# A change to a kernel

A Trainium2 kernel in Tile. Each change is traced through the code before it is run; then its result is given, and at the end why.

## The inputs

From the reference program:

~~~python
kernel_name = 'mk_sandwich_d2_jaxref_r8_0720e9'
~~~

The reference program's inputs, by name, type and shape:

~~~text
L0_attn_h: float32 [2, 512, 256]
L0_attn_wq: float32 [2048, 256]
L0_attn_bq: float32 [2048]
L0_attn_wk: float32 [2048, 256]
L0_attn_bk: float32 [2048]
L0_attn_wv: float32 [2048, 256]
L0_attn_bv: float32 [2048]
L0_attn_wo: float32 [256, 2048]
L0_attn_bo: float32 [256]
L0_attn_ln_g: float32 [256]
L0_attn_ln_b: float32 [256]
L0_ffn_gate_W_packed: int32 [2048, 128]
L0_ffn_gate_scales: float32 [2048, 8]
L0_ffn_up_W_packed: int32 [2048, 128]
L0_ffn_up_scales: float32 [2048, 8]
L0_ffn_down_W_packed: int32 [256, 1024]
L0_ffn_down_scales: float32 [256, 64]
L1_attn_W_qkv: float32 [768, 256]
L1_attn_W_out: float32 [256, 256]
L1_ffn_lut: float32 [16]
L1_ffn_gate_idx: int32 [688, 256]
L1_ffn_up_idx: int32 [688, 256]
L1_ffn_down_idx: int32 [256, 688]
~~~

## The kernel

This version passes the check below.

~~~python
import math
from collections import deque
from contextlib import ExitStack
import concourse.bass as bass
import concourse.tile as tile
from concourse import mybir
from concourse._compat import with_exitstack
from concourse.masks import make_identity
F32 = mybir.dt.float32
I32 = mybir.dt.int32
F8 = mybir.dt.float8e4
U8 = mybir.dt.uint8
SIGN = 0x80808080 - (1 << 32)
REST3 = 0x1C1C1C1C
AF = mybir.ActivationFunctionType
ALU = mybir.AluOpType
P = 128
B = 2
S = 512
D = 256
NT = S // P
NK = D // P
NH = 16
HG = 2
NG = NH // HG
DK = 128
MLP = 2048
UNIT = 512
NU = MLP // UNIT
HT = 2
TU = HT * P
NUNIT = B * NT // HT
INTER = 688
NO = -(-INTER // P)
EPS = 1e-5
EPS_LIN = 1e-9
NEG = -1e30
WARM = 21
REST = INTER - (NO - 1) * P
@with_exitstack
def sandwich_kernel(
    ctx: ExitStack,
    tc: tile.TileContext,
    x: bass.AP,
    wq: bass.AP,
    wk: bass.AP,
    wv: bass.AP,
    wo: bass.AP,
    cols: bass.AP,
    bo: bass.AP,
    cos: bass.AP,
    sin: bass.AP,
    gate_p: bass.AP,
    gate_s: bass.AP,
    up_p: bass.AP,
    up_s: bass.AP,
    down_p: bass.AP,
    down_s: bass.AP,
    wqkv: bass.AP,
    wout: bass.AP,
    lut: bass.AP,
    gate_i: bass.AP,
    up_i: bass.AP,
    down_i: bass.AP,
    out: bass.AP,
):
    nc = tc.nc
    ctx.enter_context(tc.manual_schedule())
    const = ctx.enter_context(tc.tile_pool(name="const", bufs=1))
    acts = ctx.enter_context(tc.tile_pool(name="acts", bufs=4))
    small = ctx.enter_context(tc.tile_pool(name="small", bufs=6))
    fw = ctx.enter_context(tc.tile_pool(name="fw", bufs=1))
    w1 = ctx.enter_context(tc.tile_pool(name="w1", bufs=1))
    fh = ctx.enter_context(tc.tile_pool(name="fh", bufs=2))
    psum = ctx.enter_context(tc.tile_pool(name="psum", bufs=2, space=bass.MemoryType.PSUM))
    def bank(tag):
        return psum.tile([P, 512], F32, tag=tag, name=f"ps_{tag}")
    now = [0.0]
    chains = []
    behind = deque()
    def begin(chain, delay=0.0):
        chains.append([now[0] + delay, chain])
    def poll():
        while True:
            due = [c for c in chains if c[0] <= now[0]]
            if not due:
                return
            c = min(due, key=lambda c: c[0])
            wait = next(c[1], None)
            if wait is None:
                chains.remove(c)
            else:
                c[0] = now[0] + wait
    def catch_up():
        if behind:
            behind.popleft()()
    def finish_chains():
        while chains:
            now[0] = max(now[0], min(c[0] for c in chains))
            poll()
    def matmul(out, lhsT, rhs, start, stop, **more):
        nc.tensor.matmul(out, lhsT=lhsT, rhs=rhs, start=start, stop=stop, **more)
        now[0] += (rhs.shape[-1] / 0.6 + 5) / 1e3
    def transpose(out, in_):
        nc.tensor.transpose(out, in_, ident)
        now[0] += 0.11
    x0 = [const.tile([P, NT, D], F32, name=f"x0_{b}") for b in range(B)]
    for t in range(NT):
        nc.sync.dma_start(out=x0[0][:, t, :], in_=x[0][t * P : (t + 1) * P, :])
    cols_sb = const.tile([P, 3 * NH + 2 * NK], F32, name="cols_sb")
    nc.scalar.dma_start(out=cols_sb, in_=cols)
    cos_sb = const.tile([P, S], F32, name="cos_sb")
    sin_sb = const.tile([P, S], F32, name="sin_sb")
    bo_sb = const.tile([P, D], F32, name="bo_sb")
    lut_sb = const.tile([P, 16], F32, name="lut_sb")
    def col(kind, i):
        at = {"q": 0, "k": NH, "v": 2 * NH, "g": 3 * NH, "b": 3 * NH + NK}[kind] + i
        return cols_sb[:, at : at + 1]
    mhalf = const.tile([P, NT], F32, name="mhalf")
    nc.gpsimd.memset(mhalf, -0.5)
    ident = const.tile([P, P], F32, name="ident")
    make_identity(nc, ident)
    mask = const.tile([P, S], F32, name="mask")
    def half(t, u):
        return t[:, HT * (u % 2) : HT * (u % 2) + HT, :]
    xs = [half(x0[u // 2], u) for u in range(NUNIT)]
    def stats(y, eps):
        st = small.tile([P, 6], F32, tag="st", name="st")
        mv = small.tile([P, 2], F32, tag="mv", name="mv")
        nc.vector.bn_stats(st, y)
        nc.vector.bn_aggr(mv, st)
        ve = small.tile([P, 1], F32, tag="ve", name="ve")
        nc.gpsimd.tensor_scalar(ve, mv[:, 1:2], eps, None, ALU.add)
        rstd = small.tile([P, 1], F32, tag="rstd", name="rstd")
        nc.gpsimd.tensor_tensor(rstd, ve, mhalf[:, :1], ALU.pow)
        shift = small.tile([P, 1], F32, tag="shift", name="shift")
        nc.gpsimd.tensor_scalar(shift, mv[:, 0:1], rstd, -1.0, ALU.mult, ALU.mult)
        return rstd, shift
    def add_scaled(x, y, rstd):
        nc.vector.scalar_tensor_tensor(x, y, rstd, x, ALU.mult, ALU.add)
    def norms(u, y, stage, to, eps=EPS, strided=False):
        x = [xs[u][:, j, :] for j in range(HT)]
        first = [stats(t, eps) for t in y]
        yield 1.7
        second = []
        for j in range(HT):
            add_scaled(x[j], y[j], first[j][0])
            second.append(stats(x[j], EPS))
        yield 2.4
        n = acts.tile([P, HT, D], F32, tag="ln", name=f"ln{stage}_{u}")
        for j in range(HT):
            rstd, shift = second[j]
            nc.scalar.activation(n[:, j, :], x[j], AF.Identity, bias=shift, scale=rstd)
        yield 1.3
        pt = bank("t")
        for kc in range(NK):
            for j in range(HT):
                part = n[:, j, kc::NK] if strided else n[:, j, kc * P : (kc + 1) * P]
                transpose(pt[:, kc * TU + j * P : kc * TU + (j + 1) * P], part)
        nc.scalar.copy(to.rearrange("p k t -> p (k t)"), pt)
        for j in range(HT):
            nc.scalar.activation(x[j], x[j], AF.Identity, bias=first[j][1])
        yield 0.6
    FULL = NO - 1
    wg = w1.tile([P, NK, FULL * P + 64 + REST], F32, name="wg")
    wu = w1.tile([P, NK, FULL * P], F32, name="wu")
    wd = w1.tile([P, NO, D], F32, name="wd")
    terms = deque()
    def look_up_in(scratch, pieces):
        n = [to.shape[-1] for _, to in pieces]
        ix = [scratch[:, 3 + j % 2, : n[j]].bitcast(I32) for j in range(len(pieces))]
        def fetch(j):
            if j < len(pieces):
                nc.sync.dma_start(out=ix[j], in_=pieces[j][0])
        fetch(0)
        def term(j, i):
            if i == 2:
                fetch(j + 1)
            to = pieces[j][1]
            e = to if i == 0 else scratch[:, i % 3, : n[j]]
            nc.vector.tensor_scalar(
                e, ix[j], float(i), lut_sb[:, i : i + 1], ALU.is_equal, ALU.mult
            )
            if i:
                nc.gpsimd.tensor_add(to, to, e)
        terms.extend(lambda j=j, i=i: term(j, i) for j in range(len(pieces)) for i in range(16))
    def look_up(n):
        for _ in range(min(n, len(terms))):
            terms.popleft()()
    wg_u, wu_u, wd_u = [], [], []
    xT1 = [None] * NUNIT
    with ExitStack() as at:
        wp = at.enter_context(tc.tile_pool(name="wp", bufs=2))
        vp = at.enter_context(tc.tile_pool(name="vp", bufs=2))
        qk = at.enter_context(tc.tile_pool(name="qk", bufs=2))
        pr = at.enter_context(tc.tile_pool(name="pr", bufs=2))
        ac = at.enter_context(tc.tile_pool(name="ac", bufs=1))
        dq = at.enter_context(tc.tile_pool(name="dq", bufs=1))
        wts = {}
        def load(name, gg):
            if gg >= B * NG:
                return
            src = {"q": wq, "k": wk, "v": wv, "o": wo}[name]
            shape = [P, HG, D] if name == "o" else [P, NK, HG * DK]
            wts[name, gg] = wp.tile(shape, F32, tag=f"w{name}", name=f"w{name}_{gg}")
            nc.sync.dma_start(out=wts[name, gg], in_=src[gg % NG])
        load("q", 0)
        load("k", 0)
        nc.sync.dma_start(out=cos_sb, in_=cos)
        nc.sync.dma_start(out=sin_sb, in_=sin)
        load("v", 0)
        load("v", 1)
        nc.sync.dma_start(out=lut_sb, in_=lut.to_broadcast([P, 16]))
        load("q", 1)
        load("k", 1)
        load("o", 0)
        nc.sync.dma_start(out=bo_sb, in_=bo.to_broadcast([P, D]))
        nc.sync.dma_start(out=x0[1], in_=x[1].rearrange("(t p) d -> p t d", p=P))
        warm = bank("o")
        for _ in range(WARM):
            nc.tensor.matmul(warm[:, :P], lhsT=ident, rhs=ident, start=True, stop=True)
        xT0 = [ac.tile([P, NK, S], F32, name=f"xT0_{b}") for b in range(B)]
        accs = [ac.tile([P, NT, D], F32, name=f"h_{b}") for b in range(B)]
        def first_norms(b, wait):
            n = [
                acts.tile([P, HT, D], F32, tag="ln", name=f"n0_{b}_{j}") for j in range(NT // HT)
            ]
            st = small.tile([P, NT, 6], F32, tag="st0", name="st0", bufs=2)
            mv = small.tile([P, NT, 2], F32, tag="mv0", name="mv0", bufs=2)
            ve = small.tile([P, 2, NT], F32, tag="ve0", name="ve0", bufs=2)
            rstd = small.tile([P, 2, NT], F32, tag="rstd0", name="rstd0", bufs=2)
            shift = small.tile([P, 2, NT], F32, tag="shift0", name="shift0", bufs=2)
            def factors(k, ts, scale, more):
                nc.vector.tensor_scalar(
                    ve[:, k, ts], mv[:, ts, 1], scale, more, ALU.mult, ALU.add
                )
                nc.gpsimd.tensor_tensor(rstd[:, k, ts], ve[:, k, ts], mhalf[:, ts], ALU.pow)
            def shifted(k, ts):
                nc.vector.scalar_tensor_tensor(
                    shift[:, k, ts], mv[:, ts, 0], -1.0, rstd[:, k, ts], ALU.mult, ALU.mult
                )
            def norm(k, t, to):
                nc.scalar.activation(
                    to,
                    x0[b][:, t, :],
                    AF.Identity,
                    bias=shift[:, k, t : t + 1],
                    scale=rstd[:, k, t : t + 1],
                )
            def finished(t):
                shifted(0, slice(t, t + 1))
                norm(0, t, n[t // HT][:, t % HT, :])
            for t in range(NT):
                nc.vector.bn_stats(st[:, t, :], x0[b][:, t, :])
                nc.vector.bn_aggr(mv[:, t, :], st[:, t, :])
                factors(0, slice(t, t + 1), 1.0 + EPS, EPS * EPS)
                if t:
                    finished(t - 1)
                if wait:
                    yield wait
            finished(NT - 1)
            if wait:
                yield 2 * wait
            for kc in range(NK):
                pt = bank("t")
                for t in range(NT):
                    transpose(
                        pt[:, t * P : (t + 1) * P], n[t // HT][:, t % HT, kc * P : (kc + 1) * P]
                    )
                if wait or kc == 0:
                    nc.scalar.activation(
                        xT0[b][:, kc, :], pt, AF.Identity, bias=col("b", kc), scale=col("g", kc)
                    )
                else:
                    nc.vector.tensor_scalar(
                        xT0[b][:, kc, :], pt, col("g", kc), col("b", kc), ALU.mult, ALU.add
                    )
                if wait:
                    yield wait
            yield 30.0
            every = slice(0, NT)
            factors(1, every, 1.0, EPS)
            yield 2.0
            shifted(1, every)
            yield 2.0
            h = accs[b]
            for t in range(NT):
                norm(1, t, h[:, t, :])
                nc.gpsimd.tensor_add(h[:, t, :], h[:, t, :], bo_sb)
                yield 3.0
        first = first_norms(0, 0.0)
        begin(first, next(first))
        nc.gpsimd.memset(mask, 0.0)
        nc.gpsimd.affine_select(
            out=mask,
            in_=mask,
            compare_op=ALU.is_ge,
            fill=NEG,
            base=S - P,
            pattern=[[-1, S]],
            channel_multiplier=1,
        )
        def dequantised(packed, scales, u, name, w):
            cs = slice(u * UNIT, (u + 1) * UNIT)
            pk = dq.tile([P, UNIT], I32, tag="pk", name=f"pk_{name}{u}")
            nc.sync.dma_start(out=pk, in_=packed[:, cs])
            sc = dq.tile([P, UNIT], F32, tag="sc", name=f"sc_{name}{u}")
            nc.sync.dma_start(
                out=sc, in_=scales[:, cs].unsqueeze(1).to_broadcast([8, P // 8, UNIT])
            )
            p8 = dq.tile([P, UNIT], U8, tag="p8", name="p8")
            c8 = dq.tile([P, 2, UNIT], U8, tag="c8", name="c8")
            t8 = dq.tile([P, UNIT], U8, tag="t8", name="t8")
            two, t = p8.bitcast(I32), t8.bitcast(I32)
            low, high = c8[:, 0, :].bitcast(I32), c8[:, 1, :].bitcast(I32)
            def bits():
                nc.vector.tensor_scalar(
                    t, two, 4, SIGN, ALU.logical_shift_left, ALU.bitwise_and
                )
                nc.vector.tensor_scalar(
                    low, two, 2, REST3, ALU.logical_shift_left, ALU.bitwise_and
                )
                nc.vector.tensor_tensor(low, low, t, ALU.bitwise_or)
                nc.vector.tensor_scalar(
                    high, two, 2, REST3, ALU.logical_shift_right, ALU.bitwise_and
                )
                nc.vector.scalar_tensor_tensor(
                    high, two, SIGN, high, ALU.bitwise_and, ALU.bitwise_or
                )
            def values():
                nc.vector.scalar_tensor_tensor(
                    w,
                    c8.bitcast(F8),
                    64.0,
                    sc.unsqueeze(1).to_broadcast([P, 2, UNIT]),
                    ALU.mult,
                    ALU.mult,
                )
            behind.extend([lambda: nc.scalar.copy(p8, pk), bits, values])
        jobs = deque()
        for u in range(NU):
            for src, sc, name, to in ((gate_p, gate_s, "g", wg_u), (up_p, up_s, "u", wu_u)):
                w = fw.tile([P, 2, UNIT], F32, name=f"w{name}{u}")
                jobs.append((src, sc, u, name, w))
                to.append(w)
        for u in range(NU):
            w = fw.tile([P, 2, UNIT], F32, name=f"wd{u}")
            jobs.append((down_p, down_s, u, "d", w))
            wd_u.append(w)
        scratch = fh.tile([P, 5, wg.shape[-1]], F32, tag="hT", name="scratch", bufs=1)
        pieces = [(src[:, kc, :], w[:, kc, :]) for w, src in ((wg, gate_i), (wu, up_i)) for kc in range(NK)]
        pieces += [
            tuple(t[:, o : o + 2, :].rearrange("p o d -> p (o d)") for t in (down_i, wd))
            for o in range(0, NO, 2)
        ]
        look_up_in(scratch, pieces)
        p_at = [0, 128, 384, 768]
        t_at = {0: 0, 1: 512, 3: 896, 2: 1024}
        scale = 1.0 / math.sqrt(DK)
        NS = B * NH
        qT, kT, vs, pT, ps_p, yb = {}, {}, {}, {}, {}, {}
        sums = {}
        def project(kind, i):
            b, h = divmod(i, NH)
            gg, hh = divmod(i, HG)
            w = wts[kind, gg]
            ps = bank("mm")
            for kc in range(NK):
                matmul(
                    ps, w[:, kc, hh * DK : (hh + 1) * DK], xT0[b][:, kc, :], kc == 0, kc == NK - 1
                )
            bias = col(kind, h)
            a = qk.tile([P, S], F32, tag="ra", name="ra")
            r = qk.tile([P, S], F32, tag="rr", name="rr")
            to = qk.tile([P, S], F32, tag=f"T{kind}", name=f"{kind}T")
            lo, hi = slice(0, 64), slice(64, 128)
            nc.vector.scalar_tensor_tensor(a, ps, bias, cos_sb, ALU.add, ALU.mult)
            nc.vector.scalar_tensor_tensor(
                r[lo], ps[hi], bias[hi], sin_sb[hi], ALU.add, ALU.mult
            )
            nc.vector.scalar_tensor_tensor(
                r[hi], ps[lo], bias[lo], sin_sb[lo], ALU.add, ALU.mult
            )
            nc.gpsimd.tensor_add(to, a, r)
            (qT if kind == "q" else kT)[i] = to
        def values(gg, pair, tag="mm"):
            b = gg // NG
            if pair == 0:
                vs[gg] = vp.tile([P, NT, HG * DK], F32, tag="v", name=f"v_{gg}")
            ps = bank(tag)
            for j in range(2):
                t = 2 * pair + j
                for kc in range(NK):
                    matmul(
                        ps[:, j * TU : (j + 1) * TU],
                        xT0[b][:, kc, t * P : (t + 1) * P],
                        wts["v", gg][:, kc, :],
                        kc == 0,
                        kc == NK - 1,
                    )
            nc.scalar.copy(vs[gg][:, 2 * pair : 2 * pair + 2, :].rearrange("p t d -> p (t d)"), ps)
        def scores(i, it, ps):
            p, mn = ps_p[i]
            n = (it + 1) * P
            nc.vector.tensor_tensor_reduce(
                out=p[:, p_at[it] : p_at[it] + n],
                in0=ps,
                in1=mask[:, S - n :],
                scale=-scale,
                scalar=3e38,
                op0=ALU.add,
                op1=ALU.min,
                accum_out=mn[:, it : it + 1],
            )
        def score_matmul(i, it, ps):
            n = (it + 1) * P
            matmul(ps, qT[i][:, it * P : n], kT[i][:, :n], True, True)
        def exps(i, it):
            p, mn = ps_p[i]
            pi = p[:, p_at[it] : p_at[it] + (it + 1) * P]
            nc.scalar.activation(
                pi,
                pi,
                AF.Exp,
                bias=mn[:, it : it + 1],
                scale=-1.0,
                accum_out=sums[i][:, it : it + 1],
            )
        def transposed_p(i, jts):
            p, _ = ps_p[i]
            if 0 in jts:
                pT[i] = pr.tile([P, 1280], F32, tag="pT", name="pT", bufs=1)
            pt = bank("t")
            n = 0
            for jt in jts:
                for it in range(jt, NT):
                    transpose(
                        pt[:, n : n + P], p[:, p_at[it] + jt * P : p_at[it] + (jt + 1) * P]
                    )
                    n += P
            nc.scalar.copy(pT[i][:, t_at[jts[0]] : t_at[jts[0]] + n], pt[:, :n])
        oT = {}
        def attended(i):
            gg, hh = divmod(i, HG)
            po = bank("t")
            for jt in range(NT):
                n = S - jt * P
                matmul(
                    po[:, jt * P :],
                    vs[gg][:, jt, hh * DK : (hh + 1) * DK],
                    pT[i][:, t_at[jt] : t_at[jt] + n],
                    jt == 0,
                    jt == NT - 1,
                )
            oT[i] = vp.tile([P, S], F32, tag="oT", name="oT")
            nc.scalar.activation(oT[i], po, AF.Identity, bias=col("v", i % NH))
        def projected_out(i):
            b, h = divmod(i, NH)
            gg, hh = divmod(i, HG)
            if h == 0:
                yb[b] = [bank("o") for _ in range(NT // 2)]
            for t in range(NT):
                matmul(
                    yb[b][t // 2][:, (t % 2) * D : (t % 2 + 1) * D],
                    oT[i][:, t * P : (t + 1) * P],
                    wts["o", gg][:, hh, :],
                    h == 0 and t % 2 == 0,
                    h == NH - 1,
                    skip_group_check=True,
                )
        def attention_sums(b):
            for t2 in range(NT // 2):
                acc = accs[b][:, 2 * t2 : 2 * t2 + 2, :].rearrange("p t d -> p (t d)")
                nc.vector.tensor_add(acc, acc, yb[b][t2])
        def after_attention(b):
            yield 0.5
            for u in (2 * b, 2 * b + 1):
                xT1[u] = acts.tile([P, NK, TU], F32, tag="xT1", name=f"xT1_{u}")
                y = [half(accs[b], u)[:, j, :] for j in range(HT)]
                yield from norms(u, y, 1, xT1[u], strided=True)
        hT1 = {}
        def ffn_hidden(u):
            if u % 2 == 0:
                hT1[u] = fh.tile([P, MLP // P, TU], F32, tag="hT", name=f"hT_{u}", bufs=1)
            else:
                hT1[u] = late["lw"].tile([P, MLP // P, TU], F32, tag="hTb", name=f"hT_{u}")
            nc_u = UNIT // P
            for c2 in range(0, MLP // P, 2):
                pg, pu = bank("mm"), bank("s")
                for ps, ws in ((pg, wg_u), (pu, wu_u)):
                    if ps is pu:
                        yield
                    for j in range(2):
                        q, r = divmod(c2 + j, nc_u)
                        for kc in range(NK):
                            matmul(
                                ps[:, j * TU : (j + 1) * TU],
                                ws[q][:, kc, r * P : (r + 1) * P],
                                xT1[u][:, kc, :],
                                kc == 0,
                                kc == NK - 1,
                            )
                ge = fh.tile([P, 2 * TU], F32, tag="ge", name="ge")
                nc.scalar.activation(ge, pg, AF.Gelu_apprx_tanh)
                nc.vector.tensor_mul(
                    hT1[u][:, c2 : c2 + 2, :].rearrange("p c t -> p (c t)"), ge, pu
                )
                yield
        def ffn_out(u):
            po = bank("o")
            for t in range(HT):
                for c in range(MLP // P):
                    jc, nib = divmod(c, 2)
                    matmul(
                        po[:, t * D : (t + 1) * D],
                        hT1[u][:, c, t * P : (t + 1) * P],
                        wd_u[jc // 2][:, nib, (jc % 2) * D : (jc % 2 + 1) * D],
                        c == 0,
                        c == MLP // P - 1,
                    )
                    if c % 4 == 3 and (t, c) != (HT - 1, MLP // P - 1):
                        yield
            begin(after_ffn(u, po))
            yield
        def after_ffn(u, po):
            xT2[u] = late["lp"].tile([P, NK, TU], F32, tag="xT2", name=f"xT2_{u}", bufs=1)
            yield from norms(u, [po[:, j * D : (j + 1) * D] for j in range(HT)], 2, xT2[u])
            yield from linear_attention(u)
        xT2, late = {}, {}
        def slot(i):
            b, h = divmod(i, NH)
            g2, odd = divmod(i, HG)
            if odd == 0:
                load("v", g2 + 2)
            else:
                load("o", (i + 1) // 2)
                load("q", (i + 3) // 2)
                load("k", (i + 3) // 2)
            if i == NH + 1:
                attention_sums(0)
                begin(after_attention(0))
            now_in, last, done = i < NS, i > 0, not (jobs or behind)
            if now_in:
                ps_p[i] = (
                    pr.tile([P, 1280], F32, tag="p", name="p"),
                    small.tile([P, NT], F32, tag="mn", name="mn"),
                )
                sums[i] = small.tile([P, NT], F32, tag="sm", name="sm")
                s3 = bank("s")
                score_matmul(i, 3, s3)
                scores(i, 3, s3)
                s2 = bank("s")
                score_matmul(i, 2, s2[:, :384])
                score_matmul(i, 0, s2[:, 384:])
                scores(i, 2, s2[:, :384])
                exps(i, 3)
                scores(i, 0, s2[:, 384:])
            if last:
                transposed_p(i - 1, (0,))
            if now_in:
                s1 = bank("s")
                score_matmul(i, 1, s1[:, :256])
                scores(i, 1, s1[:, :256])
                exps(i, 2)
                exps(i, 0)
            if last:
                transposed_p(i - 1, (1, 3))
            if now_in:
                exps(i, 1)
            catch_up()
            look_up(0 if i == 0 else 3 if done else 2)
            if i + 1 == NS:
                next(main)
                next(main)
            if i + 1 < NS:
                project("q", i + 1)
            if jobs and i % 2 == 0 and i >= 2:
                dequantised(*jobs.popleft())
            if last:
                transposed_p(i - 1, (2,))
            if now_in:
                rs = small.tile([P, NT], F32, tag="rs", name="rs")
                nc.vector.reciprocal(rs, sums[i])
            if i + 1 < NS:
                project("k", i + 1)
            elif now_in:
                next(main)
                next(main)
            if now_in:
                p, _ = ps_p[i]
                for it in range(NT):
                    pi = p[:, p_at[it] : p_at[it] + (it + 1) * P]
                    nc.scalar.mul(pi, pi, rs[:, it : it + 1])
            if not now_in:
                next(main)
                next(main)
            if last:
                attended(i - 1)
            poll()
            if i == 0:
                values(1, 0, "t")
                values(1, 1, "t")
            elif 1 < i < NS - HG:
                values(i // 2 + 1, odd)
            if i >= NS - 2:
                assert not terms
                next(main)
                next(main)
            if last:
                projected_out(i - 1)
            poll()
            if i < NS - 2:
                look_up(1 if odd and not done else 2)
            catch_up()
        project("q", 0)
        project("k", 0)
        values(0, 0, "t")
        values(0, 1, "t")
        begin(first_norms(1, 6.0), 60.0)
        main = ffn_hidden(0)
        for i in range(NS + 1):
            slot(i)
        attention_sums(1)
        begin(after_attention(1))
    lw = late["lw"] = ctx.enter_context(tc.tile_pool(name="lw", bufs=1))
    lp = late["lp"] = ctx.enter_context(tc.tile_pool(name="lp", bufs=2))
    gp = ctx.enter_context(tc.tile_pool(name="gp", bufs=2))
    ones = lw.tile([P, TU], F32, name="ones")
    nc.gpsimd.memset(ones, 1.0)
    wqkv_sb = lw.tile([P, NK, 3 * D], F32, name="wqkv_sb")
    nc.sync.dma_start(out=wqkv_sb, in_=wqkv)
    wout_sb = lw.tile([P, NK, D], F32, name="wout_sb")
    nc.sync.dma_start(out=wout_sb, in_=wout)
    carry = {}
    def linear_attention(u):
        def flat(t):
            return t.rearrange("p k t -> p (k t)")
        def project(part, tag):
            ps = bank(tag)
            for ch in range(NK):
                for kc in range(NK):
                    matmul(
                        ps[:, ch * TU : (ch + 1) * TU],
                        wqkv_sb[:, kc, part * D + ch * P : part * D + (ch + 1) * P],
                        xT2[u][:, kc, :],
                        kc == 0,
                        kc == NK - 1,
                    )
            return ps
        def of(name, bufs=1):
            return lp.tile([P, NK, TU], F32, tag=name, name=f"{name}_{u}", bufs=bufs)
        k, q, v, ek, eq = of("k"), of("q"), of("v"), of("ek"), of("eq")
        for part, e, f in ((1, ek, k), (0, eq, q)):
            ps = project(part, "mm")
            nc.scalar.activation(flat(e), ps, AF.Relu, scale=-1.0)
            nc.scalar.activation(flat(f), ps, AF.Relu)
            yield 1.7
        ps = project(2, "s")
        nc.scalar.copy(flat(v), ps)
        for e, f in ((ek, k), (eq, q)):
            nc.scalar.activation(e, e, AF.Exp, scale=-1.0)
        for e, f in ((ek, k), (eq, q)):
            nc.vector.tensor_scalar(e, e, -1.0, 1.0, ALU.add, ALU.add)
            nc.gpsimd.tensor_add(f, f, e)
        yield 4.0
        ks, kvs, den, lT = of("ks", 2), of("kvs", 2), of("den"), of("lT")
        def running_sum(to, of_):
            for ch in range(NK):
                before = carry[to is kvs, u - 1][:, ch, TU - 1 :] if u % 2 else 0.0
                nc.vector.tensor_tensor_scan(
                    to[:, ch, :], ones, of_[:, ch, :], before, ALU.mult, ALU.add
                )
            carry[to is kvs, u] = to
        running_sum(ks, k)
        yield 1.7
        nc.vector.tensor_mul(den, q, ks)
        nc.vector.tensor_scalar(den, den, EPS_LIN, None, ALU.add)
        nc.vector.tensor_mul(v, k, v)
        yield 1.7
        running_sum(kvs, v)
        nc.gpsimd.tensor_mul(v, q, kvs)
        yield 1.7
        for ch in range(NK):
            nc.vector.reciprocal(den[:, ch, :], den[:, ch, :])
            nc.gpsimd.tensor_mul(lT[:, ch, :], v[:, ch, :], den[:, ch, :])
            yield 1.9
        yield 2.0
        po = bank("o")
        for t in range(HT):
            for ch in range(NK):
                matmul(
                    po[:, t * D : (t + 1) * D],
                    lT[:, ch, t * P : (t + 1) * P],
                    wout_sb[:, ch, :],
                    ch == 0,
                    ch == NK - 1,
                )
        yield 0.5
        t = gp.tile([P, NK, TU], F32, tag="xT3", name=f"xT3_{u}", bufs=4)
        yield from norms(u, [po[:, j * D : (j + 1) * D] for j in range(HT)], 3, t, 16 * EPS)
        xT3[u] = t
    xT3 = {}
    hT2 = [lw.tile([P, NO, TU], F32, name=f"hT2_{j}") for j in range(2)]
    for t in hT2:
        nc.gpsimd.memset(t[:, FULL, :], 0.0)
    def silu_hidden(u):
        hT = hT2[u % 2]
        def product(ps, at, w, cols):
            for kc in range(NK):
                matmul(
                    ps[: cols.stop - cols.start, at : at + TU],
                    w[:, kc, cols],
                    xT3[u][:, kc, :],
                    kc == 0,
                    kc == NK - 1,
                )
        for o in range(0, NO, 2):
            pg, pu = bank("mm"), bank("s")
            for j in range(2):
                at = j * TU
                if o + j < FULL:
                    product(pg, at, wg, slice((o + j) * P, (o + j + 1) * P))
                    product(pu, at, wu, slice((o + j) * P, (o + j + 1) * P))
                    if j == 0:
                        yield
                else:
                    product(pg, at, wg, slice(FULL * P, FULL * P + 64 + REST))
            si = gp.tile([P, 2 * TU], F32, tag="si", name="si")
            if o + 1 < FULL:
                nc.scalar.activation(si, pg, AF.Silu)
                nc.vector.tensor_mul(hT[:, o : o + 2, :].rearrange("p c t -> p (c t)"), si, pu)
            else:
                nc.scalar.activation(si[:, :TU], pg[:, :TU], AF.Silu)
                nc.vector.tensor_mul(hT[:, o, :], si[:, :TU], pu[:, :TU])
                nc.scalar.activation(si[:REST, TU:], pg[:REST, TU:], AF.Silu)
                nc.vector.tensor_mul(
                    hT[:REST, o + 1, :], si[:REST, TU:], pg[64 : 64 + REST, TU:]
                )
            yield
    def silu_out(u):
        for t in range(HT):
            po = bank("o")[:, :D]
            for o in range(NO):
                matmul(po, hT2[u % 2][:, o, t * P : (t + 1) * P], wd[:, o, :], o == 0, o == NO - 1)
            begin(written(u, t, po))
            yield
    def written(u, j, y):
        x = xs[u][:, j, :]
        rstd, shift = stats(y, EPS)
        yield 1.7
        add_scaled(x, y, rstd)
        nc.vector.tensor_scalar(x, x, shift, None, ALU.add)
        row = ((u % 2) * HT + j) * P
        nc.sync.dma_start(out=out[u // 2][row : row + P], in_=x)
    def run(work, steps=99):
        for _, _ in zip(range(steps), work):
            poll()
    hidden = main
    for u in range(NUNIT):
        run(hidden)
        if u + 1 < NUNIT:
            hidden = ffn_hidden(u + 1)
            run(hidden, 2)
        run(ffn_out(u))
    hidden = None
    for u in range(NUNIT):
        while u not in xT3:
            now[0] = max(now[0], min(c[0] for c in chains))
            poll()
        run(hidden or silu_hidden(u))
        hidden = silu_hidden(u + 1) if u + 1 in xT3 else None
        if hidden:
            run(hidden, 2)
        run(silu_out(u))
    finish_chains()
def _layout(i):
    import numpy as np
    i = {k: np.asarray(v) for k, v in i.items()}
    a0, f0, a1, f1 = "L0_attn_", "L0_ffn_", "L1_attn_", "L1_ffn_"
    def by_group(w):
        return w.reshape(NG, HG * DK, NK, P).transpose(0, 3, 2, 1)
    def by_head(v):
        return v.reshape(-1, P).T
    def by_parity(w):
        return w.reshape(MLP // 256, P, 2, -1).transpose(3, 0, 2, 1).reshape(-1, MLP)
    def contracted(w):
        return w.reshape(w.shape[0], -1, P).transpose(2, 1, 0)
    theta = (1.0 / 10000.0 ** (np.arange(0, DK, 2, dtype=np.float32) / np.float32(DK))).astype(np.float32)
    freqs = np.arange(S, dtype=np.float32)[None, :] * theta[:, None]
    cos = np.cos(freqs).astype(np.float32)
    sin = np.sin(freqs).astype(np.float32)
    gate_idx, up_idx, down_idx = (i[f1 + f"{n}_idx"] for n in ("gate", "up", "down"))
    full = (NO - 1) * P
    gap = np.zeros((64 - REST, D), gate_idx.dtype)
    gate_idx = np.concatenate([gate_idx, gap, up_idx[full:]])
    down_idx = np.pad(down_idx, ((0, 0), (0, NO * P - INTER)), constant_values=16)
    named = {
        "x": i[a0 + "h"],
        "wq": by_group(i[a0 + "wq"]),
        "wk": by_group(i[a0 + "wk"]),
        "wv": by_group(i[a0 + "wv"]),
        "wo": i[a0 + "wo"].reshape(D, NG, HG, DK).transpose(1, 3, 2, 0),
        "cols": np.concatenate([by_head(i[a0 + n]) for n in ("bq", "bk", "bv", "ln_g", "ln_b")], axis=1),
        "bo": i[a0 + "bo"][None, :],
        "cos": np.concatenate([cos, cos]),
        "sin": np.concatenate([sin, -sin]),
        "gate_p": by_parity(i[f0 + "gate_W_packed"]),
        "gate_s": by_parity(i[f0 + "gate_scales"]),
        "up_p": by_parity(i[f0 + "up_W_packed"]),
        "up_s": by_parity(i[f0 + "up_scales"]),
        "down_p": contracted(i[f0 + "down_W_packed"]).reshape(P, -1),
        "down_s": i[f0 + "down_scales"].reshape(D, 8, 8).transpose(2, 1, 0).reshape(8, -1),
        "wqkv": contracted(i[a1 + "W_qkv"]),
        "wout": contracted(i[a1 + "W_out"]),
        "lut": i[f1 + "lut"][None, :],
        "gate_i": contracted(gate_idx),
        "up_i": contracted(up_idx[:full]),
        "down_i": contracted(down_idx),
    }
    return {k: np.ascontiguousarray(v) for k, v in named.items()}
def kernel(**inputs):
    import concourse.bacc as bacc
    from concourse.bass_utils import run_bass_kernel_spmd
    nc = bacc.Bacc("TRN2", target_bir_lowering=False, num_devices=1)
    arrays, args = {}, {}
    for name, a in _layout(inputs).items():
        arrays[f"in_{name}"] = a
        args[name] = nc.dram_tensor(
            f"in_{name}", a.shape, mybir.dt.from_np(a.dtype), kind="ExternalInput"
        ).ap()
    args["out"] = nc.dram_tensor("out_0", (B, S, D), F32, kind="ExternalOutput").ap()
    with tile.TileContext(nc) as tc:
        sandwich_kernel(tc, **args)
    r = run_bass_kernel_spmd(nc, [arrays], core_ids=[0])
    return r.results[0]["out_0"]
~~~

## The check

Each version is built for the chip and then run in the instruction-level simulator with its race detector on. The run must end, and the outputs must be finite and agree with the reference within bounds. A version can fail by a data race, a semaphore race, a deadlock, NaN or inf, wrong values, a read of memory that it has not written, or a refusal by the build. The simulator fills memory that was never written with NaN and refuses most reads of bytes that still belong to an earlier tile. Tile gives a tile its slot at its first write; tiles of one tag take their slots in the order in which the code first writes them, while other ready work may be reordered; a deadlock over slots is found when the kernel is built.

## Change 1, to the kernel above

~~~diff
--- before.py
+++ after.py
@@ -36,6 +36,7 @@
 EPS_LIN = 1e-9
 NEG = -1e30
 WARM = 21
+EARLY = 3
 REST = INTER - (NO - 1) * P
 @with_exitstack
 def sandwich_kernel(
@@ -100,7 +101,7 @@
             poll()
     def matmul(out, lhsT, rhs, start, stop, **more):
         nc.tensor.matmul(out, lhsT=lhsT, rhs=rhs, start=start, stop=stop, **more)
-        now[0] += (rhs.shape[-1] / 0.6 + 5) / 1e3
+        now[0] += (math.prod(rhs.shape[1:]) / 0.6 + 5) / 1e3
     def transpose(out, in_):
         nc.tensor.transpose(out, in_, ident)
         now[0] += 0.11
@@ -220,7 +221,11 @@
         for _ in range(WARM):
             nc.tensor.matmul(warm[:, :P], lhsT=ident, rhs=ident, start=True, stop=True)
         xT0 = [ac.tile([P, NK, S], F32, name=f"xT0_{b}") for b in range(B)]
-        accs = [ac.tile([P, NT, D], F32, name=f"h_{b}") for b in range(B)]
+        def in_order(b, kc):
+            return xT0[b][:, kc, :].rearrange("p (t a j) -> p t j a", t=NT, j=4)
+        acc = ac.tile([P, NT, D], F32, name="h")
+        turned = ac.tile([P, 4, 13, 32], F32, name="turned")
+        holder = [None]
         def first_norms(b, wait):
             n = [
                 acts.tile([P, HT, D], F32, tag="ln", name=f"n0_{b}_{j}") for j in range(NT // HT)
@@ -267,29 +272,33 @@
                     transpose(
                         pt[:, t * P : (t + 1) * P], n[t // HT][:, t % HT, kc * P : (kc + 1) * P]
                     )
+                to, of_ = in_order(b, kc), pt.rearrange("p (t j a) -> p t j a", t=NT, j=4)
                 if wait or kc == 0:
                     nc.scalar.activation(
-                        xT0[b][:, kc, :], pt, AF.Identity, bias=col("b", kc), scale=col("g", kc)
+                        to, of_, AF.Identity, bias=col("b", kc), scale=col("g", kc)
                     )
                 else:
                     nc.vector.tensor_scalar(
-                        xT0[b][:, kc, :], pt, col("g", kc), col("b", kc), ALU.mult, ALU.add
+                        to, of_, col("g", kc), col("b", kc), ALU.mult, ALU.add
                     )
                 if wait:
                     yield wait
             yield 30.0
+            while holder[0] is not None:
+                yield 4.0
+            holder[0] = b
             every = slice(0, NT)
             factors(1, every, 1.0, EPS)
             yield 2.0
             shifted(1, every)
             yield 2.0
-            h = accs[b]
             for t in range(NT):
-                norm(1, t, h[:, t, :])
-                nc.gpsimd.tensor_add(h[:, t, :], h[:, t, :], bo_sb)
+                norm(1, t, acc[:, t, :])
+                nc.gpsimd.tensor_add(acc[:, t, :], acc[:, t, :], bo_sb)
                 yield 3.0
         first = first_norms(0, 0.0)
         begin(first, next(first))
+        nc.gpsimd.memset(turned, 0.0)
         nc.gpsimd.memset(mask, 0.0)
         nc.gpsimd.affine_select(
             out=mask,
@@ -353,9 +362,8 @@
             tuple(t[:, o : o + 2, :].rearrange("p o d -> p (o d)") for t in (down_i, wd))
             for o in range(0, NO, 2)
         ]
-        look_up_in(scratch, pieces)
+        look_up_in(scratch, pieces[:EARLY])
         p_at = [0, 128, 384, 768]
-        t_at = {0: 0, 1: 512, 3: 896, 2: 1024}
         scale = 1.0 / math.sqrt(DK)
         NS = B * NH
         qT, kT, vs, pT, ps_p, yb = {}, {}, {}, {}, {}, {}
@@ -367,7 +375,7 @@
             ps = bank("mm")
             for kc in range(NK):
                 matmul(
-                    ps, w[:, kc, hh * DK : (hh + 1) * DK], xT0[b][:, kc, :], kc == 0, kc == NK - 1
+                    ps, w[:, kc, hh * DK : (hh + 1) * DK], in_order(b, kc), kc == 0, kc == NK - 1
                 )
             bias = col(kind, h)
             a = qk.tile([P, S], F32, tag="ra", name="ra")
@@ -426,29 +434,29 @@
                 scale=-1.0,
                 accum_out=sums[i][:, it : it + 1],
             )
-        def transposed_p(i, jts):
-            p, _ = ps_p[i]
-            if 0 in jts:
-                pT[i] = pr.tile([P, 1280], F32, tag="pT", name="pT", bufs=1)
-            pt = bank("t")
-            n = 0
-            for jt in jts:
-                for it in range(jt, NT):
-                    transpose(
-                        pt[:, n : n + P], p[:, p_at[it] + jt * P : p_at[it] + (jt + 1) * P]
-                    )
-                    n += P
-            nc.scalar.copy(pT[i][:, t_at[jts[0]] : t_at[jts[0]] + n], pt[:, :n])
+        def turned_p(i):
+            p, _ = ps_p.pop(i)
+            for it in reversed(range(NT)):
+                n = it + 1
+                nc.vector.transpose(
+                    turned[:, :, 3 * it : 3 * it + n, :].rearrange("p j t b -> p t j b"),
+                    p[:, p_at[it] : p_at[it] + n * P].rearrange("p (t j a) -> p t j a", t=n, j=4),
+                )
+            pT[i] = pr.tile([P, 4, 13, 32], F32, tag="pT", name="pT", bufs=1)
+            for j in range(4):
+                nc.sync.dma_start(
+                    out=pT[i][:, j].rearrange("p t b -> p (t b)"),
+                    in_=turned[32 * j : 32 * j + 32].rearrange("a j t b -> a j (t b)"),
+                )
         oT = {}
         def attended(i):
             gg, hh = divmod(i, HG)
             po = bank("t")
             for jt in range(NT):
-                n = S - jt * P
                 matmul(
                     po[:, jt * P :],
                     vs[gg][:, jt, hh * DK : (hh + 1) * DK],
-                    pT[i][:, t_at[jt] : t_at[jt] + n],
+                    pT[i][:, :, 4 * jt : 10 + jt : 3, :].rearrange("p i t b -> p t i b"),
                     jt == 0,
                     jt == NT - 1,
                 )
@@ -470,14 +478,17 @@
                 )
         def attention_sums(b):
             for t2 in range(NT // 2):
-                acc = accs[b][:, 2 * t2 : 2 * t2 + 2, :].rearrange("p t d -> p (t d)")
-                nc.vector.tensor_add(acc, acc, yb[b][t2])
+                h = acc[:, 2 * t2 : 2 * t2 + 2, :].rearrange("p t d -> p (t d)")
+                nc.vector.tensor_add(h, h, yb[b][t2])
         def after_attention(b):
             yield 0.5
             for u in (2 * b, 2 * b + 1):
-                xT1[u] = acts.tile([P, NK, TU], F32, tag="xT1", name=f"xT1_{u}")
-                y = [half(accs[b], u)[:, j, :] for j in range(HT)]
+                xT1[u] = late.get("lw", acts).tile(
+                    [P, NK, TU], F32, tag="xT1", name=f"xT1_{u}", bufs=2
+                )
+                y = [half(acc, u)[:, j, :] for j in range(HT)]
                 yield from norms(u, y, 1, xT1[u], strided=True)
+            holder[0] = None
         hT1 = {}
         def ffn_hidden(u):
             if u % 2 == 0:
@@ -532,14 +543,14 @@
             g2, odd = divmod(i, HG)
             if odd == 0:
                 load("v", g2 + 2)
+                load("o", g2)
             else:
-                load("o", (i + 1) // 2)
                 load("q", (i + 3) // 2)
                 load("k", (i + 3) // 2)
-            if i == NH + 1:
+            if i == NH + 2:
                 attention_sums(0)
                 begin(after_attention(0))
-            now_in, last, done = i < NS, i > 0, not (jobs or behind)
+            now_in, done = i < NS, not (jobs or behind)
             if now_in:
                 ps_p[i] = (
                     pr.tile([P, 1280], F32, tag="p", name="p"),
@@ -555,62 +566,46 @@
                 scores(i, 2, s2[:, :384])
                 exps(i, 3)
                 scores(i, 0, s2[:, 384:])
-            if last:
-                transposed_p(i - 1, (0,))
-            if now_in:
                 s1 = bank("s")
                 score_matmul(i, 1, s1[:, :256])
                 scores(i, 1, s1[:, :256])
                 exps(i, 2)
                 exps(i, 0)
-            if last:
-                transposed_p(i - 1, (1, 3))
-            if now_in:
                 exps(i, 1)
             catch_up()
-            look_up(0 if i == 0 else 3 if done else 2)
-            if i + 1 == NS:
+            look_up(0 if i == 0 else 2 if done else 1)
+            for kind in "qk":
+                if i + 1 < NS:
+                    project(kind, i + 1)
+                elif i <= NS:
+                    next(main)
+                    next(main)
+                if kind == "q":
+                    if jobs and i % 2 == 0 and i >= 2:
+                        dequantised(*jobs.popleft())
+                    if now_in:
+                        rs = small.tile([P, NT], F32, tag="rs", name="rs")
+                        nc.vector.reciprocal(rs, sums[i])
+            if now_in:
+                p, _ = ps_p[i]
+                for it in reversed(range(NT)):
+                    pi = p[:, p_at[it] : p_at[it] + (it + 1) * P]
+                    nc.scalar.mul(pi, pi, rs[:, it : it + 1])
+            if 2 <= i < NS + 2:
+                projected_out(i - 2)
+            if 1 <= i < NS + 1:
+                attended(i - 1)
+            poll()
+            if now_in:
+                turned_p(i)
+            if i < NS - HG:
+                values(i // 2 + 1, odd)
+            elif i <= NS:
                 next(main)
                 next(main)
-            if i + 1 < NS:
-                project("q", i + 1)
-            if jobs and i % 2 == 0 and i >= 2:
-                dequantised(*jobs.popleft())
-            if last:
-                transposed_p(i - 1, (2,))
-            if now_in:
-                rs = small.tile([P, NT], F32, tag="rs", name="rs")
-                nc.vector.reciprocal(rs, sums[i])
-            if i + 1 < NS:
-                project("k", i + 1)
-            elif now_in:
-                next(main)
-                next(main)
-            if now_in:
-                p, _ = ps_p[i]
-                for it in range(NT):
-                    pi = p[:, p_at[it] : p_at[it] + (it + 1) * P]
-                    nc.scalar.mul(pi, pi, rs[:, it : it + 1])
-            if not now_in:
-                next(main)
-                next(main)
-            if last:
-                attended(i - 1)
-            poll()
-            if i == 0:
-                values(1, 0, "t")
-                values(1, 1, "t")
-            elif 1 < i < NS - HG:
-                values(i // 2 + 1, odd)
-            if i >= NS - 2:
-                assert not terms
-                next(main)
-                next(main)
-            if last:
-                projected_out(i - 1)
             poll()
             if i < NS - 2:
-                look_up(1 if odd and not done else 2)
+                look_up(2 if done else 0)
             catch_up()
         project("q", 0)
         project("k", 0)
@@ -618,7 +613,7 @@
         values(0, 1, "t")
         begin(first_norms(1, 6.0), 60.0)
         main = ffn_hidden(0)
-        for i in range(NS + 1):
+        for i in range(NS + 2):
             slot(i)
         attention_sums(1)
         begin(after_attention(1))
@@ -632,6 +627,9 @@
     wout_sb = lw.tile([P, NK, D], F32, name="wout_sb")
     nc.sync.dma_start(out=wout_sb, in_=wout)
     carry = {}
+    scratch = lw.tile([P, 5, wu.shape[-1]], F32, name="scratch2")
+    assert not terms
+    look_up_in(scratch, pieces[EARLY:])
     def linear_attention(u):
         def flat(t):
             return t.rearrange("p k t -> p (k t)")
@@ -755,6 +753,7 @@
     def run(work, steps=99):
         for _, _ in zip(range(steps), work):
             poll()
+            look_up(1)
     hidden = main
     for u in range(NUNIT):
         run(hidden)
@@ -763,6 +762,7 @@
             run(hidden, 2)
         run(ffn_out(u))
     hidden = None
+    assert not terms
     for u in range(NUNIT):
         while u not in xT3:
             now[0] = max(now[0], min(c[0] for c in chains))
~~~

### Trace

1. The diff, hunk by hunk.
- `EARLY = 3`; `matmul` costs by `math.prod(rhs.shape[1:])`.
- `accs` becomes one `acc`; new tile `turned` [P,4,13,32], `holder`, and view `in_order`.
- `first_norms` writes `xT0` through `in_order` and waits on `holder`; `turned` gets a memset.
- `look_up_in(scratch, pieces[:EARLY])`; `t_at` goes.
- `project` reads `in_order`; `turned_p` replaces `transposed_p` (vector transposes plus four DMAs into `pT`); `attended` reads strided `pT`.
- `attention_sums` and `after_attention` use `acc`; `xT1` moves partly to `lw`, bufs=2.
- `slot`: loads, lookup rates, place of `next(main)`, two trailing slots; the in-slot `assert not terms` goes.
- `scratch2`, second `look_up_in`, `look_up(1)` in `run`, a later assert.

2. Token order. Does permuting the keys keep the products right? `in_order` views storage `(t a j)` as `t j a`, so stored column 4a+j of block t holds token 32j+a, and `vs` partition 4a+j is that token. `turned_p` gives `turned[32J+a, j, 3it+t, b]` = p[query 32J+b of it, key 32j+a of t]. The DMA, source `a j (t b)`, puts it at `pT[4a+j, J, 3it+t, b]`. The partitions agree. `project` reads in natural token order through the same view. This closes.

3. The slice `4*jt : 10+jt : 3`. jt=0 gives 0,3,6,9; jt=1 gives 4,7,10; jt=3 gives 12. These are 3it+jt for it≥jt, and 4-jt blocks of 128 fill `po[:, jt*P:]`. Indices 1, 2 and 5 are never transposed into, but the DMA reads them; `nc.gpsimd.memset(turned, 0.0)` wrote them first. No unwritten read follows.

4. Operands. The vector engine page of the Trainium skill states that its transpose works in 32×32 blocks and goes to SBUF; the views here end in runs of 32 and lie in SBUF. The DMA has 32×4 against 128 rows, and 4·416 elements per partition leave as four rows; its source steps inside a partition only. The matmul's moving view has 512 columns at most, one bank.

5. Weights and v. `load("o", g2)` at slot 2·g2 reuses the slot of g2-2, whose last head 2·g2-3 is projected at slot 2·g2-1. The second load of o 0 in slot 0 only supersedes an unread tile. `values(2,0)` in slot 2 follows `attended(1)`, the last reader of `vs[0]`. `attended(i-1)` precedes `turned_p(i)`, so the single `pT` slot turns over in order. All close.

6. `acc` and `holder`. Batch 0 fills it from about 30 µs. A slot is about 11 µs, so `attention_sums(0)` at slot 18 falls near 200 µs, after head 15 was projected in slot 17. `holder[0] = None` comes some 13 µs later, and batch 1 fills `acc` by about slot 23, well before slot 33 ends. `yb[1]` is taken in slot 18 after the sums. This closes.

7. Space. Persistent pools: const about 16.2K bytes, acts 12288, fw 49152, w1 17280, fh 20480, small about 2000; about 117.5K bytes. Late pools: lw 1024+6144+2048+12288+16384+4096+12800 = 54784, lp 24576, gp 12288, together 91648. The sum is about 209,100 against about 212,800 usable. The attention pools sum to 87,040, which is less. It fits.

8. Lookup counts. Three pieces give 48 terms. The twelve jobs pop at slots 2 to 24, and `behind` empties in slot 25, so `done` is true from slot 26. Slots 1 to 25 take 1 each: 25. Slots 26 to 29 take 2+2: 16, total 41. Slots 30 to 32 take 2 each: the last term goes in slot 33. The assert after the loop holds. The second set has 64 terms; `run` steps are 2+2+8, 14+2+8, 14+2+8, 14+8 = 82, so that assert holds too.

9. Does `scratch` still own its slot when `hT_0` comes? `scratch` is `fh.tile(..., tag="hT", bufs=1)`, and `hT1[0]` has the same tag and `bufs=1`. The old slot asserted that no terms were left before the first `next(main)`. Now slot 30 falls into `elif i <= NS: next(main); next(main)`. The first call issues the pg matmuls; the second issues the pu matmuls, Gelu and `nc.vector.tensor_mul(hT1[u][...], ge, pu)`, the first write of `hT_0`.

10. Terms gone by that line: 41 plus the 2 of slot 30's mid-slot lookup, so 43. Five remain, j=2 with i=11 to 15. Each reads `ix[2]`, which is `scratch[:, 3]`, and writes and reads `scratch[:, i % 3]`. They are traced in slots 31, 32 and 33, after the `hT_0` write. Slots 31 and 32 each write six more `next` steps of `hT_0` in between.

11. So the only `hT` slot is freed after the term of slot 33, while the vector multiply of slot 30 needs it. The terms run `nc.vector.tensor_scalar`, on the same engine, behind that multiply; the vector page's wait rules and the PSUM page call its queue strict FIFO. Under `tc.manual_schedule()` with code order kept, the multiply waits for instructions behind it. Could reordering save it? The five terms need only `scratch`, `lut_sb` and `wu`, not `hT_0`, so a scheduler free to hoist them could escape. How far manual scheduling permits that is not printed; the name and the hand interleaving point to code order.

12. Remaining places. `main` yields 16 times; slots 30, 31 and 32 use 2+6+6 = 14, so no `next` overruns. `xT1_2` and `xT1_3` go to `lw`, already set when their chain polls. Nothing else fails.

13. Weighing: the layout, the counts and the space hold. The one fault is the circular wait over the single `hT` slot, five terms deep. It should be met at the build as a deadlock, unless ready vector work is moved ahead of the blocked multiply.

Verdict before the run: it deadlocks (chance of passing: 30 in 100).

### Result

The version deadlocked.

~~~text
DeadlockException: Deadlock detected!
Tile hT_0_2971 (needed by I-2984, InstTensorTensor from kernel.py::516) is waiting for a slot of tag 'hT' of pool 'fh' (bufs=1); all of that tag's slots are held by scratch_224.
Tile ps_s_2991 (needed by I-2992, InstMatmult from kernel.py::103) is waiting for a slot of tag 's' of pool 'psum' (bufs=2); all of that tag's slots are held by ps_s_2973, ps_s_2988.
If the tiles on a line above must be live at the same time, raise bufs= for their tag or give some of them another tag.
  line 832, in kernel: with tile.TileContext(nc) as tc:
~~~

## Trying a fix

Steps 9 to 11 found it: `hT_0_2971`, needed by vector multiply I-2984, waits for `scratch_224` (`bufs=1`) with five terms untraced. The `ps_s` line likely follows from that block. A repair must finish all 48 terms before slot 30; odd early slots can take one more.

~~~diff
--- before.py
+++ after.py
@@ -606,5 +606,5 @@
             poll()
             if i < NS - 2:
-                look_up(2 if done else 0)
+                look_up(2 if done else odd)
             catch_up()
         project("q", 0)
~~~

Slots 1 to 25 now take 25 + 13 = 38 terms, slots 26 and 27 four each, and slot 28 the last two, so `scratch` frees its slot before `hT_0` is written in slot 30. No tile is added, and the later 64 terms still meet 82 steps. The remaining risk is a fault in the late pools or the turned layout that the build never reached. Chance of passing: 84 in 100.

The patched version passed the check.

The pass confirms that the deadlock is gone. It shows nothing on a chip, where the patched version was not run. The patch cures the fault by pacing the queue. "must finish all 48 terms before slot 30" is false: slot 30's own mid-slot `look_up` comes before the write. Starting `main` only after the last term would also break this wait. An `assert not terms` before that `next(main)` cures nothing; it would only name the fault at the build.

## Why change 1 failed

Tile gives a tile its slot at its first write, as the check's text says, and a tag with one slot passes on only after the last use of the tile that holds it. The lookups and the multiply that first writes `hT1[0]` run on the vector engine in code order here, so every lookup on `scratch` has to be traced before that multiply; change 1 left five behind it. Before the change, `assert not terms` stood ahead of the `next(main)` calls of the late slots and guarded the end-of-slot pair.

On a chip. The build stops while the instructions are being ordered, so no program exists and nothing reaches a chip.

The trace in hindsight. The verdict before the run was right. Steps 9 to 11 decided it, and the counts of steps 8 and 10 hold. Step 6 closes, but its times for the two fills of `acc` and for the release of `holder` are false: a chain moves only when `poll()` is called, twice a slot, so batch 0 fills `acc` from slot 4, near 56 µs, the steps of `after_attention(0)` spread over slots 18 to 23 instead of some 13 µs, and batch 1 fills `acc` near slot 28, still before slot 33 ends. The failing run settles step 11's open doubt: the five terms were not moved ahead of the blocked multiply. That step rested on a guess about `manual_schedule`, whose behaviour is not printed. It also credits the strict FIFO queue to the vector page's wait rules; those rules tell when an instruction is held, and the words strict FIFO stand on the PSUM and tensor engine pages. The trace named no second fault, and the patched version passed with none showing.

To carry over. When a change slows a queue of deferred work on a tile, or brings forward the first write of a later tile that takes over its slot, count the items traced before that later tile's first write, and check where any removed assertion on the queue stood.
